# A change to a kernel

A Trainium2 kernel in raw Bass. Each change is traced through the code before it is run; then its result is given, and at the end why.

## The inputs

From the reference program:

~~~python
kernel_name = 'mk_gps_d1_gnn_r32_6e814c'
~~~

The reference program's inputs, by name, type and shape:

~~~text
x: float32 [3125, 256]
src: int32 [50000]
dst: int32 [50000]
L0_gnn_W: float32 [8, 256, 256]
L0_gnn_att_src: float32 [8, 256]
L0_gnn_att_dst: float32 [8, 256]
L0_gnn_bias_gat: float32 [8, 256]
L0_gnn_gate_weights: float32 [8]
L0_gnn_ln_gamma: float32 [256]
L0_gnn_ln_beta: float32 [256]
L0_gnn_Wo: float32 [256, 256]
L0_gnn_bo: float32 [256]
L0_mix_w_norm1: float32 [256]
L0_mix_w_qkv: float32 [256, 768]
L0_mix_w_out: float32 [256, 256]
L0_mix_b_out: float32 [256]
L0_mix_w_norm2: float32 [256]
L0_ffn_gate_w: float32 [256, 16]
L0_ffn_gate_b: float32 [16]
L0_ffn_w1: float32 [16, 256, 512]
L0_ffn_b1: float32 [16, 512]
L0_ffn_w2: float32 [16, 512, 256]
L0_ffn_b2: float32 [16, 256]
L0_ffn_gamma: float32 [256]
L0_ffn_beta: float32 [256]
~~~

## The kernel

This version passes the check below. Parts that the changes do not touch are left out, as marked.

~~~python
from contextlib import ExitStack
import concourse.bass as bass
from concourse import mybir
P = 128
N, D, H = 3125, 256, 8
KD = D // P
NT = -(-N // P)
NP = NT * P
LAST = N - (NT - 1) * P
NE = 50000
CHUNKS = -(-NE // P)
DW = P // H
WINDOWS = -(-N // DW)
STEPS = CHUNKS + WINDOWS - 1
G, HG = 16, 8
GROUPS = -(-STEPS // G)
SJ = -(-(GROUPS * G) // P)
SP_ = SJ * P
# ... lines 19 to 26 stand in the diff
HD = D // QH
E, F, FK = 16, 512, 512 // P
TILES = 2 * NP // P + E
SLOTS = TILES * P
PART = NP + P
REC = 2 * E + 4
LN_EPS, RMS_EPS, ATT_EPS = 1e-5, 1e-6, 1e-6
# ... lines 34 to 37 left out
AX = mybir.AxisListType
ds = bass.ds
class Count:
    def __init__(self, sem, n=1, base=0):
        self.sem, self.n, self.base = sem, n, base
# ... lines 43 to 48 left out
def wait(eng, count, t, k=None):
    v = count.at(t, k)
    if not isinstance(v, int) or v > 0:
        eng.wait_ge(count.sem, v)
def pipeline(eng, n, stages, U=2, extra=2, between=None):
# ... lines 54 to 57 left out
        for lag, stage in stages:
# ... lines 59 to 69 left out
        for lag, stage in stages:
# ... lines 71 to 73 left out
def tile(T, t, lo, hi):
    return T[:, t, lo:hi] if isinstance(t, int) else T[:, ds(t, 1), lo:hi].rearrange("p t f -> p (t f)")
def col(T, t, n=1):
    return T[:, t * n:t * n + n] if isinstance(t, int) else T[:, ds(t * n, n)]
def row(T, t):
    return T[t * P:(t + 1) * P, :] if isinstance(t, int) else T[ds(t * P, P), :]
def at_row(ap):
    return bass.IndirectOffsetOnAxis(ap=ap, axis=0)
class Line:
    def __init__(self, sem):
        self.sem, self.n = sem, 0
    def on(self, eng):
        self.eng = eng
        return self
    def do(self, ins):
        ins.then_inc(self.sem, 1)
        self.n += 1
        self.eng.wait_ge(self.sem, self.n)
class Loads:
    def __init__(self, sem):
        self.sem, self.n = sem, 0
    def expect(self, n):
        self.n += n
    def wait(self, eng, but=0):
        eng.wait_ge(self.sem, 16 * (self.n - but))
def build(nc, a, out):
    with ExitStack() as top:
        def dram(name, shape, dt=F32):
            return nc.dram_tensor(name, shape, dt, kind="Internal").ap()
        def sb(name, shape, dt=F32, ctx=top):
            return ctx.enter_context(nc.sbuf_tensor(name, shape, dt))
        def ps(ctx, name, shape=(P, 512)):
            return ctx.enter_context(nc.psum_tensor(name, list(shape), F32))
        def sem(name):
            return top.enter_context(nc.semaphore(name))
        node_rows = dram("node_rows", (NP, RW))
# ... lines 110 to 112 left out
        agg_rows = dram("agg_rows", (GROUPS * G, P, D))
        cst = sb("cst", [P, 4 * P + 16 + SJ + 2 * NT + 1 + HG * H + 2 * E + 2 * P + G + 1])
        ident, tri, ones, same_win = (cst[:, i * P:(i + 1) * P] for i in range(4))
# ... lines 116 to 127 left out
        eps = sb("eps", [P, 3])
# ... lines 129 to 133 left out
        qT = both_y.rearrange("p (k n) -> p k n", k=KD)
        y_all = both_y.rearrange("p (t f) -> p t f", f=D)
        node_ctx = ExitStack()
        xna = sb("xna", [P, NT, RW], ctx=node_ctx)
        ad = sb("ad", [P, NT, H], ctx=node_ctx)
        kvd = sb("kvd", [P, KD, P + 4], ctx=node_ctx)
        gw = sb("gw", [P, H], ctx=node_ctx)
# ... lines 141 to 146 stand in the diff
        s_gate = sem("s_gate")
        edge_ctx = ExitStack()
        srcT = sb("srcT", [P, CHUNKS], U32, edge_ctx)
        step_tab = sb("step_tab", [1, SP_ // G, TAB], I32, edge_ctx)
        free_at = sb("free_at", [1, FETCHES], I32, edge_ctx)
# ... lines 152 to 224 left out
                    def store(t, c, r):
                        wait(sp, a_sb, t)
                        sp.sem_inc(s_gate, 1)
                        wait(sp, copied, t)
                        sp.sem_inc(s_gate, 1)
                        sp.dma_start(row(node_rows, t), tile(xna, t, 0, RW)).then_inc(moves.sem, 16)
# ... lines 231 to 468 left out
        ad_step = dram("ad_step", (SP_, P))
        MW = HG * (H + 1)
        top_rows = dram("top_rows", (GROUPS * G, DW * MW + H + 1))
        with ExitStack() as ctx:
            gad = sb("gad", [P, SJ, P], ctx=ctx)
# ... lines 474 to 480 stand in the diff
            eqT = sb("eqT", [P, V2, 2, P], ctx=ctx)
            adb = sb("adb", [P, V2, 3 * P], ctx=ctx)
# ... lines 483 to 486 left out
            after = sb("after", [P, P], ctx=ctx)
# ... lines 488 to 499 left out
            acc = sb("acc", [P, V3, HG, D + 2], ctx=ctx)
# ... lines 501 to 507 left out
            o1 += SJ * DW + SP_
            mall, resetT = flat[:, o1:o1 + SP_], flat[:, o1 + SP_:o1 + 2 * SP_]
            mdT = flat[:, o1 + 2 * SP_:o1 + 4 * SP_].rearrange("p (j d i h) -> p j d i h", d=DW, i=2, h=H)
            pM, pS, pC = ps(ctx, "pM"), ps(ctx, "pS"), ps(ctx, "pC")
            pO = [ps(ctx, f"pO{i}") for i in range(PB)]
# ... lines 513 to 524 stand in the diff
            masks, eqT_ps, eqT_sb = qkv_ps.then(NT, 2), normed.then(NT), copied.then(NT)
            z_ps, z_low, z_sb, stat = elu_e.then(NT), Count(sem("z_low")), v_sb.then(NT), Count(sem("stat"), 9)
            lm_in, chain_ps, share, rs_ps = qk_sb.then(NT), a_sb.then(NT, 2), Count(sem("share"), 2), kv_done.then(NT)
            turned, p_in, tl_in = Count(sem("turned"), 2), Count(sem("p_in")), qT_ps.then(NT)
            td_in_ps, td_in = Count(sem("td_in_ps")), qT_sb.then(NT)
            pw_in, prod, acced, den_in = Count(sem("pw_in"), 2), Count(sem("prod"), G), Count(sem("acced"), G), Count(sem("den_in"))
            md_ps, md_sb = Count(sem("md_ps")), Count(sem("md_sb"))
            UPTO, CHAIN, AFTER, CARRY, TOP, LESS, SCALE, KEEP, LASTS = range(1, 10)
            def groups(stages):
                for tau in range(GROUPS + max(lag for lag, _ in stages)):
# ... lines 535 to 562 stand in the diff
                    dve.memset(dall[:, :], 0.0)
                    dve.memset(adb[:, :, :], 0.0)
                    line.do(dve.memset(co[:, 0:1], -BIG))
                    consts.wait(dve)
                    for k in range(KD):
                        ins = dve.tensor_scalar(betaR[:, k, :], ones, gam[:, 1, k:k + 1], None, ALU.mult)
# ... lines 569 to 627 left out
                        def stage(g):
                            wait(dve, p_in, g)
                            wait(dve, prod, g - 1, (i + 1) * HG)
                            s = slice(i * HG, (i + 1) * HG)
                            dve.tensor_tensor(pw[:, i, :, :].rearrange("p s (d h) -> p s d h", h=H), pexp[:, g % V2, s, :].unsqueeze(2).to_broadcast([P, HG, DW, H]),
                                              eq[:, g % V3, s, :].unsqueeze(3).to_broadcast([P, HG, DW, H]), ALU.mult).then_inc(pw_in.sem, 1)
                        return stage
                    def accumulate(s):
                        def stage(g):
# ... lines 637 to 641 left out
                            if n:
                                dve.wait_ge(acced.sem, n)
                            if s == 0:
                                wait(dve, stat, g, KEEP)
                            before = acc[:, k % V3, s % HG - 1, 0:D + 1] if s % HG else acc[:, (k - 1) % V3, HG - 1, 0:D + 1]
                            dve.scalar_tensor_tensor(out=acc[:, k % V3, s % HG, 0:D + 1], in0=before, scalar=rsc[:, g % V2, s:s + 1],
# ... lines 648 to 655 stand in the diff
                    dve.tensor_tensor(mm_.rearrange("p j (d h) -> p j d h", h=H), ml[:, :, :, 0:H], has.unsqueeze(3).to_broadcast([P, SJ, DW, H]), ALU.add).then_inc(md_sb.sem, 1)
                    line.do(dve.tensor_tensor(resetT, keepT, firstT[:, :], ALU.add))
                    line.do(dve.tensor_scalar(resetT, resetT, -1.0, BIG, ALU.add, ALU.mult))
                    wait(dve, md_ps, 0)
                    for j in range(2):
                        s = slice(j * 4 * P, min((j + 1) * 4 * P, SP_))
                        before = mall[:, 4 * P - 1:4 * P] if j else -BIG
                        ins = dve.tensor_tensor_scan(mall[:, s], resetT[:, s], pO[j][:, 0:s.stop - s.start], before, ALU.add, ALU.max)
# ... lines 664 to 674 left out
                def _(act):
# ... lines 676 to 707 left out
                    def last_flags(g):
                        wait(act, td_in_ps, g - V2)
                        act.activation(topl[:, g % V2, :, H], steps_of(lastT, g), ACT.Copy).then_inc(tl_in.sem, 1)
                    def copy_top(g):
# ... lines 712 to 714 left out
                        act.activation(topd[:, g % V2, :, :], td_ps.rearrange("p (i c) -> p i c", i=2), ACT.Copy).then_inc(td_in.sem, 1)
                    def keep_den(i):
                        def stage(g):
                            k = 2 * g + i
# ... lines 719 to 725 stand in the diff
                    for k in range(KD):
                        mm = pe.matmul(pO[0][:, 0:D], betaR[:, k, :], WoT[:, k, :], start=(k == 0), stop=(k == KD - 1))
                    mm.then_inc(cw_ps, 1)
                    pe.wait_ge(v_cw, 2)
                    def eq_turn(g):
# ... lines 731 to 735 left out
                    def scores(g):
# ... lines 737 to 767 left out
                    def product(lo, hi):
                        def stage(g):
                            for s in range(lo, hi):
                                n = g * G + s
                                if s % 4 == 0:
                                    at[:] = nc.values_load_multi_w_load_instructions(step_tab[0:1, g, s:s + 4], engines=(mybir.EngineType.PE,), min_val=0, max_val=RING - 1,
                                                                                  skip_runtime_bounds_check_because="a chunk's slot")[1]
                                    if s % HG == 0:
                                        wait(pe, pw_in, g, s // HG + 1)
                                        pe.sem_inc(s_gate, 1)
                                if n >= PB:
                                    pe.wait_ge(acced.sem, n - PB + 1)
                                    pe.sem_inc(s_gate, 1)
# ... lines 781 to 788 stand in the diff
                        mm = pe.transpose(pO[j // 4][:, j % 4 * P:(j % 4 + 1) * P], mm_[:, j, :], ident)
                    mm.then_inc(md_ps.sem, 1)
                    for i in (1, 0):
                        wait(pe, md_sb, 1 - i) if i == 0 else wait(pe, den_in, 2 * GROUPS - 1)
# ... lines 793 to 796 left out
                def _(sp):
                    sp.wait_ge(s_gad, 16 * SJ)
                    sp.dma_start(ad_step.rearrange("(j p) n -> p j n", p=P), gad[:, :, :]).then_inc(moves.sem, 16)
                    moves.wait(sp, 1)
                    sp.dma_start(adsd[:, :, :], ad_step.rearrange("(g s) (d h) -> (s d) g h", s=HG, h=H)).then_inc(moves.sem, 16)
                    sp.dma_start(bg[:, :, :], a["bias_gat"].partition_broadcast(P)).then_inc(consts.sem, 16)
                    sp.dma_start(WoT[:, :, :], a["WoT"].rearrange("(k p) n -> p k n", p=P)).then_inc(consts.sem, 16)
# ... lines 804 to 823 stand in the diff
                    for j in range(SJ):
# ... lines 825 to 831 stand in the diff
                    moves.wait(sp)
        edge_ctx.close()
        W = sb("W_again", [P, KD, H, D], ctx=node_ctx)
# ... lines 835 to 993 stand in the diff
            own = sb("own", [P, 2, H, D], ctx=ctx)
            aT = sb("aT", [P, 2, H * KD, P], ctx=ctx)
# ... lines 996 to 1013 left out
            pA = [ps(ctx, f"pa{i}") for i in range(4)]
            pW, pG, pX, pY = ps(ctx, "pW_"), ps(ctx, "pG_"), ps(ctx, "pX_"), ps(ctx, "pY_")
            consts.expect(3)
            s_AG, s_xo = [sem(f"s_AG{c}") for c in range(2)], [sem(f"s_xo{c}") for c in range(2)]
            lr_in, own_in, agg_in, aT_ps = Count(sem("lr_in")), Count(sem("own_in")), Count(sem("agg_in")), Count(sem("aT_ps"), 4)
# ... lines 1019 to 1024 stand in the diff
                return [Count(sem(name + "_sum")), Count(sem(name + "_mom"), 2), Count(sem(name + "_std")), Count(sem(name + "_inv")), Count(sem(name + "_out"))]
            r_sum, r_mom, r_std, r_inv, r_out = r_norm = norm_counts("res")
            y_sum, y_mom, y_std, y_inv, y_out = y_norm = norm_counts("y")
            with nc.Block() as block:
                @block.sync
                def _(sp):
                    sp.dma_start(betb[:, :], a["ffn_beta"].partition_broadcast(P)).then_inc(consts.sem, 16)
                    sp.dma_start(gtw[:, :, :], a["ffn_gate_w"].rearrange("(k p) n -> p k n", p=P)).then_inc(consts.sem, 16)
                    sp.dma_start(gtb[:, :], a["ffn_gate_b"].partition_broadcast(P)).then_inc(consts.sem, 16)
# ... lines 1034 to 1040 stand in the diff
                def _(pool):
                    def gather(t, c, r):
                        wait(pool, agg_in, t - 2)
                        pool.sem_inc(s_gate, 1)
                        pool.tensor_copy(lr[:, c:c + 1], col(last_row, t)).then_inc(lr_in.sem, 1)
                        wait(pool, lr_in, t)
                        pool.sem_inc(s_gate, 1)
                        pool.indirect_dma_start(AG[:, c, :, :].rearrange("p h f -> p (h f)"), None,
                                                agg_rows.rearrange("s (d h) f -> (s d) (h f)", h=H), at_row(lr[:, c:c + 1])).then_inc(s_AG[c], 16)
# ... lines 1050 to 1055 stand in the diff
                        wait(pool, y_sum, t)
                        if not isinstance(r, int) or r > 0:
                            pool.wait_ge(s_xo[c], r * 16)
                        pool.tensor_tensor(xo[:, c, :], tile(x2, t, 0, D), betb[:, :], ALU.add).then_inc(xo_in.sem, 1)
                    def move_y(t, c, r):
# ... lines 1061 to 1063 left out
                        pool.sem_inc(s_gate, 1)
                        pool.tensor_copy(ysc[:, c, :], tile(y_all, t, 0, D)).then_inc(y_moved.sem, 1)
                    def scatter(t, c, r):
                        wait(pool, placed, t)
                        wait(pool, y_moved, t)
# ... lines 1069 to 1075 stand in the diff
                def _(act):
                    def own_rows(t, c, r):
# ... lines 1078 to 1080 left out
                        for h in range(H):
                            ins = act.activation(own[:, c, h, :], tile(xna, t, 0, D), ACT.Copy, scale=al[:, 1, t, h:h + 1] if isinstance(t, int) else al[:, 1, ds(t, 1), h:h + 1].rearrange("p t h -> p (t h)"))
# ... lines 1083 to 1089 left out
                        def stage(t, c, r):
                            wait(act, counts[1], t)
                            act.activation(st[:, c, i, 7:8], st[:, c, i, 7:8], ACT.Sqrt, bias=eps[:, 0:1]).then_inc(counts[2].sem, 1)
# ... lines 1093 to 1165 left out
                def _(dve):
# ... lines 1167 to 1182 left out
                    def residual(t, c, r):
                        wait(dve, w_ps, t)
                        wait(dve, xg_in, t)
# ... lines 1186 to 1191 stand in the diff
                    def stats(i, counts):
                        def stage(t, c, r):
                            wait(dve, counts[0], t)
                            dve.sem_inc(s_gate, 1)
                            dve.bn_stats(st[:, c, i, 0:6], source(i, t, c)).then_inc(counts[1].sem, 1)
                        return stage
                    def moments(i, counts):
                        def stage(t, c, r):
                            wait(dve, counts[1], t, 1)
                            dve.sem_inc(s_gate, 1)
                            dve.bn_aggr(st[:, c, i, 6:8], st[:, c, i, 0:6]).then_inc(counts[1].sem, 1)
                        return stage
                    def inverse(i, counts):
                        def stage(t, c, r):
                            wait(dve, counts[2], t)
                            dve.reciprocal(st[:, c, i, 7:8], st[:, c, i, 7:8]).then_inc(counts[3].sem, 1)
# ... lines 1208 to 1266 left out
                    T, L = [(7, top(i)) for i in range(10)], [(8, place(i)) for i in range(5)]
# ... lines 1268 to 1283 left out
        T = sb("T", [P, NT, 2, E], ctx=experts_ctx)
# ... lines 1285 to 1310 left out
                def _(sp):
                    sp.dma_start(jn[:, :], a["tile_no"][:, :]).then_inc(consts.sem, 16)
                    sp.dma_start(b1[:, :, :], a["ffn_b1"][:, :, :]).then_inc(consts.sem, 16)
                    load_weights(sp, 0)
                    clear(sp, 0)
                    sp.dma_start(b2[:, :, :], a["ffn_b2"].partition_broadcast(P)).then_inc(b2_in, 16)
                    moves.wait(sp)
                @block.scalar
                def _(act):
                    clear(act, 1)
# ... lines 1321 to 1344 left out
                def _(pool):
                    pool.memset(zero[:, :], 0.0).then_inc(zero_in, 1)
# ... lines 1347 to 1399 left out
                    def turn(j, c, r):
                        pe.wait_ge(s_xe[c % S3], (nth(c, r, S3) + 1) * 16)
                        wait(pe, xeT_sb, j - 2)
                        for k in range(KD):
                            mm = pe.transpose(pX[c % 2][:, k * P:(k + 1) * P], xe[:, c % S3, k * P:(k + 1) * P], ident)
                        mm.then_inc(xeT_ps.sem, 1)
# ... lines 1406 to 1455 left out
                def _(pool):
                    def store(j, c, r):
                        wait(pool, ye_sb, j)
                        pool.sem_inc(s_gate, 1)
                        pool.dma_start(row(ys_rows, j), ye[:, c % 2, :]).then_inc(s_ye[c % 2], 16)
                    pipeline(pool, TILES, [(0, store)], U, S3)
                    for c in range(2):
                        pool.wait_ge(s_ye[c], 16 * (TILES // 2))
# ... lines 1464 to 1481 left out
                def _(pool):
                    for t in range(NT):
                        wait(pool, v_in, t - U)
                        for k in range(2):
                            pool.indirect_dma_start(g[:, t % U, k, :], None, ys_rows[:, :], at_row(slot[:, k, t:t + 1])).then_inc(s_g[t % U], 16)
                @block.scalar
                def _(act):
                    def std(t, c, r):
                        wait(act, v_mom, t)
                        act.activation(sf[:, c, 7:8], sf[:, c, 7:8], ACT.Sqrt, bias=eps[:, 0:1]).then_inc(v_sd.sem, 1)
                    pipeline(act, NT, [(0, std)], U, U)
# ... lines 1493 to 1515 left out
                    def scaled(t, c, r):
                        if not isinstance(t, int) or t >= 2:
                            dve.wait_ge(s_out[c % 2], nth(c, r) * 16)
                        wait(dve, v_mom, t)
                        dve.scalar_tensor_tensor(out=o[:, c % 2, :], in0=v[:, c, :], scalar=sf[:, c, 6:7], in1=gb[:, :], op0=ALU.subtract, op1=ALU.mult).then_inc(o_in.sem, 1)
# ... lines 1521 to 1532 left out
                    def store(t, c, r):
                        wait(sp, o_in, t)
                        sp.dma_start(row(out, t), o[:, c % 2, :]).then_inc(s_out[c % 2], 16)
# ... lines 1536 to 1581 left out
~~~

## The check

Each version is built for the chip and then run in the instruction-level simulator with its race detector on. The run must end, and the outputs must be finite and agree with the reference within bounds. A version can fail by a data race, a semaphore race, a deadlock, NaN or inf, wrong values, a read of memory that it has not written, or a refusal by the build. The simulator fills memory that was never written with NaN and refuses most reads of bytes that still belong to an earlier tile.

## Change 1, to the kernel above

~~~diff
--- before.py
+++ after.py
@@ -19,8 +19,10 @@
 ONE, AS = D, D + 1
 RW = 272
 DST_PAD = 4080
-RING, FETCH = 48, 4
+RING, FETCH = 40, 4
 FETCHES = -(-CHUNKS // FETCH)
+PARTS = 4
+HP = HG // PARTS
 TAB = 20
 BIG = 1e30
 QH = 8
@@ -141,6 +143,7 @@
         WoT = sb("WoT", [P, KD, D], ctx=node_ctx)
         gwb = sb("gwb", [P, D], ctx=node_ctx)
         bob = sb("bob", [P, D], ctx=node_ctx)
+        ms = sb("ms", [P, NT], ctx=node_ctx)
         v_chain = Line(sem("v_chain"))
         consts = Loads(sem("consts_loaded"))
         moves = Loads(sem("sp_moved"))
@@ -474,7 +477,7 @@
             adsd = sb("adsd", [P, SP_ // HG, H], ctx=ctx)
             s_gad = sem("s_gad")
             moves.expect(2)
-            V2, V3, PB = 2, 3, 5
+            V2, V3, PB = 2, 3, 4
             rows = sb("rows", [P, RING, RW], ctx=ctx)
             asb = sb("asb", [P, V2, G, H], ctx=ctx)
             eq = sb("eq", [P, V3, G, DW], ctx=ctx)
@@ -513,12 +516,23 @@
             eq_ps, z_ps_ = pM[:, 0:2 * P], pM[:, 2 * P:3 * P]
             ex_ps, tl_ps, td_ps = pS[:, 0:P], pS[:, P:2 * P], pS[:, 2 * P:2 * P + 2 * MW]
             rs_ps_, last_ps, car_ps = (pC[:, i * G:(i + 1) * G] for i in range(3))
-            banks = pO + [pM]
+            pX = ps(ctx, "pMix")
+            banks = pO + [pM, pX]
+            mix_rows = dram("mix_rows", (NP, D))
+            wo, mbo = sb("wo", [P, KD, D], ctx=ctx), sb("mix_bo", [1, D], ctx=ctx)
+            rz = sb("rz", [P, 2 * QH], ctx=ctx)
+            on = sb("on", [P, D], ctx=ctx)
+            onT = sb("onT", [P, KD, P], ctx=ctx)
+            sq = sb("sq", [P, D], ctx=ctx)
+            hx = sb("hx", [P, 2, D], ctx=ctx)
+            s_x2 = [sem(f"s_x2{c}") for c in range(2)]
+            num_ps, on_sb, onT_ps, onT_sb, h_ps = Count(sem("num_ps")), Count(sem("on_sb"), 3), Count(sem("onT_ps")), Count(sem("onT_sb")), Count(sem("h_ps"))
+            rms, mixed = Count(sem("rms")), Count(sem("mixed"))
             gam = sb("gam", [P, 2, KD], ctx=ctx)
             betaR = sb("betaR", [P, KD, P], ctx=ctx)
             v_cw, cw_ps = sem("v_cw"), sem("cw_ps")
-            consts.expect(5)
-            s_rows = [sem(f"s_rows{c}") for c in range(2)]
+            consts.expect(7)
+            s_rows = [sem(f"s_rows{c}") for c in range(4)]
             s_flg, s_top = [sem(f"s_flg{c}") for c in range(V2)], sem("s_top")
             s_agg = [sem(f"s_agg{c}") for c in range(V3)]
             fetched, as_in = sem("fetched"), Count(sem("as_in"))
@@ -535,28 +549,30 @@
                     for lag, stage in stages:
                         if 0 <= tau - lag < GROUPS:
                             stage(tau - lag)
+            def node_tile(stage):
+                return lambda t: stage(t) if t < NT else None
             def steps_of(T, g, n=1):
                 return T[:, g * G:(g + n) * G]
             def turns_of(k):
-                return 16 * (k // V3)
+                return PARTS * 16 * (k // V3)
             with nc.Block() as block:
                 @block.gpsimd
                 def _(pool):
                     for j in range(SJ):
                         pool.indirect_dma_start(gad[:, j, :], None, ad_rows.rearrange("(w d) h -> w (d h)", d=DW), at_row(rowc[:, 1, j:j + 1])).then_inc(s_gad, 16)
-                    def landed(q):
-                        pool.wait_ge(s_rows[q % len(s_rows)], 16 * FETCH * (q // len(s_rows)) + 16 * len(range(q * FETCH, min((q + 1) * FETCH, CHUNKS))))
-                        pool.sem_inc(fetched, len(range(q * FETCH, min((q + 1) * FETCH, CHUNKS))))
-                    for q in range(FETCHES):
-                        if q * FETCH >= RING:
-                            steps = pool.value_load(free_at[0:1, q:q + 1], min_val=1, max_val=GROUPS * G)
+                    def landed(k):
+                        pool.wait_ge(s_rows[k % len(s_rows)], 16 * (k // len(s_rows) + 1))
+                        pool.sem_inc(fetched, 1)
+                    for k in range(CHUNKS):
+                        if k >= len(s_rows):
+                            landed(k - len(s_rows))
+                        if k >= RING and k % FETCH == 0:
+                            steps = pool.value_load(free_at[0:1, k // FETCH:k // FETCH + 1], min_val=1, max_val=GROUPS * G)
                             pool.wait_ge(prod.sem, steps)
                             pool.sem_inc(s_gate, 1)
-                        for k in range(q * FETCH, min((q + 1) * FETCH, CHUNKS)):
-                            pool.indirect_dma_start(rows[:, k % RING, :], None, node_rows[:, :], at_row(srcT[:, k:k + 1])).then_inc(s_rows[q % len(s_rows)], 16)
-                        if q:
-                            landed(q - 1)
-                    landed(FETCHES - 1)
+                        pool.indirect_dma_start(rows[:, k % RING, :], None, node_rows[:, :], at_row(srcT[:, k:k + 1])).then_inc(s_rows[k % len(s_rows)], 16)
+                    for k in range(CHUNKS - len(s_rows), CHUNKS):
+                        landed(k)
                 @block.vector
                 def _(dve):
                     line = v_chain.on(dve)
@@ -648,8 +664,24 @@
                                                      in1=pO[n % PB][:, 0:D + 1], op0=ALU.mult, op1=ALU.add).then_inc(acced.sem, 1)
                         return 2, stage
                     add = [accumulate(s) for s in range(G)]
+                    z_of = pX[:, 0:KD * (P + 4)].rearrange("p (g n) -> p g n", g=KD)
+                    @node_tile
+                    def z_sum(t):
+                        wait(dve, num_ps, t)
+                        dve.tensor_scalar(rz[:, 0:QH].rearrange("p (g b) -> p g b", g=KD), z_of[:, :, P:P + 4], ATT_EPS, None, ALU.add).then_inc(on_sb.sem, 1)
+                    @node_tile
+                    def z_inverse(t):
+                        wait(dve, on_sb, t, 1)
+                        dve.reciprocal(rz[:, QH:2 * QH], rz[:, 0:QH]).then_inc(on_sb.sem, 1)
+                    @node_tile
+                    def divide(t):
+                        wait(dve, on_sb, t, 2)
+                        for g in range(KD):
+                            ins = dve.tensor_tensor(on[:, g * P:(g + 1) * P].rearrange("p (b m) -> p b m", m=HD), z_of[:, g, 0:P].rearrange("p (b m) -> p b m", m=HD),
+                                                    rz[:, QH + g * 4:QH + g * 4 + 4].unsqueeze(2).to_broadcast([P, 4, HD]), ALU.mult)
+                        ins.then_inc(on_sb.sem, 1)
                     groups([(2, spread(0)), (2, spread(1)), add[0], add[1], (1, leaky), (1, max_upto), add[2], add[3], (1, max_chain), (1, max_after), add[4], add[5],
-                            (1, max_carry), add[6], (1, max_top), (1, max_less), add[7], (0, mask_eq), add[8], (0, mask_ad), add[9], (1, old_scale), add[10],
+                            (1, max_carry), add[6], (1, max_top), (1, max_less), add[7], (0, z_sum), (0, mask_eq), (0, z_inverse), add[8], (0, divide), (0, mask_ad), add[9], (1, old_scale), add[10],
                             (1, old_keep), add[11], (1, top_lasts), *add[12:]])
                     dve.wait_ge(s_top, 16 * (GROUPS + SJ))
                     line.do(dve.tensor_scalar(has[:, :, :], ml[:, :, :, H], -1.0, BIG, ALU.add, ALU.mult))
@@ -719,7 +751,22 @@
                             wait(act, acced, g, (i + 1) * HG)
                             act.activation(dall[:, k * HG:(k + 1) * HG], acc[:, k % V3, :, D], ACT.Copy).then_inc(den_in.sem, 1)
                         return stage
-                    groups([(1, fifth), (1, last_flags), (1, last_max), (3, keep_den(0)), (3, keep_den(1)), (1, shrink), (1, exps), (0, copy_eq), (1, copy_top), (0, copy_as)])
+                    @node_tile
+                    def copy_on(t):
+                        wait(act, onT_ps, t)
+                        act.activation(onT[:, :, :], pX[:, 0:D].rearrange("p (k f) -> p k f", k=KD), ACT.Copy).then_inc(onT_sb.sem, 1)
+                    @node_tile
+                    def mean_square(t):
+                        wait(act, h_ps, t)
+                        wait(act, rms, t - 1)
+                        act.activation(sq[:, :], pX[:, 0:D], ACT.Square, scale=D ** -0.5, accum_out=ms[:, t:t + 1]).then_inc(rms.sem, 1)
+                    @node_tile
+                    def copy_h(t):
+                        if t >= 2:
+                            act.wait_ge(s_x2[t % 2], 16 * (t // 2))
+                        act.activation(hx[:, t % 2, :], pX[:, 0:D], ACT.Copy).then_inc(mixed.sem, 1)
+                    groups([(1, mean_square), (1, copy_h), (1, fifth), (1, last_flags), (1, last_max), (3, keep_den(0)), (3, keep_den(1)), (1, shrink), (1, exps), (0, copy_eq),
+                            (1, copy_top), (0, copy_on), (0, copy_as)])
                 @block.tensor
                 def _(pe):
                     pe.wait_ge(v_cw, 1)
@@ -781,8 +828,28 @@
                                 pe.matmul(pO[n % PB][:, 0:D + 1], pw[:, s // HG, s % HG, :], rows[:, ds(at[s % 4], 1), 0:D + 1].rearrange("p c f -> p (c f)"),
                                           start=True, stop=True).then_inc(prod.sem, 1)
                         return 2, stage
-                    groups([product(0, 2), (1, scores), product(2, 5), (1, last_heads), product(5, 7), (1, carries), product(7, 9), (1, turn_back), (0, eq_turn), product(9, 12),
-                            (1, shares), product(12, 14), (1, tops), product(14, 16)])
+                    consts.wait(pe)
+                    @node_tile
+                    def num(t):
+                        wait(pe, mixed, t - 1)
+                        for g in range(KD):
+                            mm = pe.matmul(pX[:, g * (P + 4):(g + 1) * (P + 4)], qT[:, g, t * P:(t + 1) * P], kvd[:, g, :], start=True, stop=True)
+                        mm.then_inc(num_ps.sem, 1)
+                    @node_tile
+                    def turn(t):
+                        wait(pe, on_sb, t)
+                        for k in range(KD):
+                            mm = pe.transpose(pX[:, k * P:(k + 1) * P], on[:, k * P:(k + 1) * P], ident)
+                        mm.then_inc(onT_ps.sem, 1)
+                    @node_tile
+                    def out_proj(t):
+                        wait(pe, onT_sb, t)
+                        for k in range(KD):
+                            pe.matmul(pX[:, 0:D], onT[:, k, :], wo[:, k, :], start=(k == 0), stop=False)
+                        pe.matmul(pX[:, 0:D], ones[0:1, :], mbo[0:1, :], start=False, stop=False)
+                        pe.matmul(pX[:, 0:D], ident, tile(xna, t, 0, D), start=False, stop=True).then_inc(h_ps.sem, 1)
+                    groups([(1, out_proj), product(0, 2), (1, scores), product(2, 5), (1, last_heads), (0, num), product(5, 7), (1, carries), product(7, 9), (1, turn_back), (0, eq_turn),
+                            product(9, 12), (1, shares), product(12, 14), (1, tops), (0, turn), product(14, 16)])
                     wait(pe, md_sb, 0)
                     wait(pe, acced, GROUPS - 1)
                     for j in range(SJ):
@@ -804,20 +871,30 @@
                     sp.dma_start(gam[:, 0, :], a["ln_gamma"][:, :]).then_inc(consts.sem, 16)
                     sp.dma_start(gam[:, 1, :], a["ln_beta"][:, :]).then_inc(consts.sem, 16)
                     sp.dma_start(bob[:, :], a["bo"].partition_broadcast(P)).then_inc(consts.sem, 16)
+                    sp.dma_start(wo[:, :, :], a["mix_w_out"].rearrange("(k p) n -> p k n", p=P)).then_inc(consts.sem, 16)
+                    sp.dma_start(mbo[:, :], a["mix_b_out"].partition_broadcast(1)).then_inc(consts.sem, 16)
+                    @node_tile
+                    def store_x2(t):
+                        wait(sp, mixed, t)
+                        sp.dma_start(row(mix_rows, t), hx[:, t % 2, :]).then_inc(s_x2[t % 2], 16)
                     def load_flags(g):
                         wait(sp, stat, g - V2, TOP)
                         sp.dma_start(flg[:, g % V2, :], flag_rows[g * G * H:(g + 1) * G * H, :]).then_inc(s_flg[g % V2], 16)
                     def store(i):
                         def stage(g):
                             k = 2 * g + i
-                            wait(sp, acced, g, (i + 1) * HG)
-                            sp.dma_start(agg_rows[k * HG:(k + 1) * HG, :, :].rearrange("s p f -> p s f"), acc[:, k % V3, :, 0:D]).then_inc(s_agg[k % V3], 16)
+                            for q in range(PARTS):
+                                wait(sp, acced, g, i * HG + (q + 1) * HP)
+                                sp.dma_start(agg_rows[k * HG + q * HP:k * HG + (q + 1) * HP, :, :].rearrange("s p f -> p s f"),
+                                             acc[:, k % V3, q * HP:(q + 1) * HP, 0:D]).then_inc(s_agg[k % V3], 16)
                         return stage
                     def store_top(g):
                         wait(sp, td_in, g)
                         by_half = top_rows.rearrange("(t s) w -> t (s w)", s=HG)[2 * g:2 * g + 2, 0:P * MW]
                         sp.dma_start(by_half.rearrange("i (p c) -> p i c", c=MW), topd[:, g % V2, :, :]).then_inc(s_top, 16)
-                    groups([(0, load_flags), (2, store(0)), (1, store_top), (2, store(1))])
+                    groups([(0, load_flags), (1, store_x2), (2, store(0)), (1, store_top), (2, store(1))])
+                    for c in range(2):
+                        sp.wait_ge(s_x2[c], 16 * len(range(c, NT, 2)))
                     tops = top_rows[:, 0:DW * MW].rearrange("n (d c) -> n d c", c=MW)[:, :, 0:H + 1]
                     sp.wait_ge(s_top, 16 * GROUPS)
                     wait(sp, prod, GROUPS - 1)
@@ -825,7 +902,7 @@
                         n = min(P, GROUPS * G - j * P)
                         sp.dma_start(ml[0:n, j, :, :], tops[j * P:j * P + n, :, :]).then_inc(s_top, 16)
                     for c in range(V3):
-                        sp.wait_ge(s_agg[c], 16 * len(range(c, 2 * GROUPS, V3)))
+                        sp.wait_ge(s_agg[c], PARTS * 16 * len(range(c, 2 * GROUPS, V3)))
                     wait(sp, md_sb, 3)
                     moves.expect(1)
                     sp.dma_start(md_rows.rearrange("(j p d) m -> p j (d m)", p=P, d=DW), mdT.rearrange("p j d i h -> p j (d i h)")).then_inc(moves.sem, 16)
@@ -835,159 +912,67 @@
         x2 = sb("x2", [P, NT, D], ctx=node_ctx)
         al = sb("al", [P, 2, NT, H], ctx=node_ctx)
         with ExitStack() as ctx:
-            U = 4
-            qs = sb("qs", [P, U, KD, P], ctx=ctx)
-            xt = sb("xt", [P, U, D], ctx=ctx)
-            wo = sb("wo", [P, KD, D], ctx=ctx)
-            bo_, wn2 = sb("mix_bo", [P, D], ctx=ctx), sb("wn2", [P, D], ctx=ctx)
-            rz = sb("rz", [P, 2, 2 * QH], ctx=ctx)
-            on = sb("on", [P, 2, D], ctx=ctx)
-            onT = sb("onT", [P, 2, KD, P], ctx=ctx)
-            nb = sb("nb", [P, 2, D], ctx=ctx)
-            hh = sb("hh", [P, 2, D], ctx=ctx)
-            sq = sb("sq", [P, D], ctx=ctx)
-            hw = sb("hw", [P, 2, D], ctx=ctx)
-            ms = sb("ms", [P, 2, 2], ctx=ctx)
             mdw = sb("mdw", [P, 2, DW * 2 * H], ctx=ctx)
+            HX = 5
+            hxs = sb("hxs", [P, NT, D], ctx=ctx)
+            wn2, hw = sb("wn2", [P, D], ctx=ctx), sb("hw", [P, 2, D], ctx=ctx)
+            s_hx, rms_in = [sem(f"s_hx{c}") for c in range(NT // HX)], sem("rms_in")
+            consts.expect(1)
             mdg = sb("mdg", [P, NT, 2, H], ctx=ctx)
             es = sb("es", [P, 4, NT, H], ctx=ctx)
             md_win = dram("md_win", (2 * P * DW, 2 * H))
-            pN = [ps(ctx, f"pN{c}") for c in range(2)]
-            pT = [ps(ctx, f"pnT{c}") for c in range(2)]
-            pH = [ps(ctx, f"pH{c}") for c in range(2)]
-            consts.expect(3)
-            s_q, s_xt = [sem(f"s_q{c}") for c in range(U)], [sem(f"s_xt{c}") for c in range(U)]
-            num_ps, on_sb, onT_ps, onT_sb, h_ps = Count(sem("num_ps")), Count(sem("on_sb"), 3), Count(sem("onT_ps")), Count(sem("onT_sb")), Count(sem("h_ps"))
-            h_sb, rms, hw_in, mixed = Count(sem("h_sb")), Count(sem("rms"), 2), Count(sem("hw_in")), Count(sem("mixed"), 3)
-            nb_in, xt_in = Count(sem("nb_in")), Count(sem("xt_in"))
             s_mdw, al_in, al_ex = sem("s_mdw"), sem("al_in"), sem("al_ex")
             with nc.Block() as block:
                 @block.sync
                 def _(sp):
-                    sp.dma_start(wo[:, :, :], a["mix_w_out"].rearrange("(k p) n -> p k n", p=P)).then_inc(consts.sem, 16)
-                    sp.dma_start(bo_[:, :], a["mix_b_out"].partition_broadcast(P)).then_inc(consts.sem, 16)
-                    sp.dma_start(wn2[:, :], a["mix_w_norm2"].partition_broadcast(P)).then_inc(consts.sem, 16)
                     for k in range(KD):
                         sp.dma_start(W[:, k, :, :], a["W"][:, k * P:(k + 1) * P, :].rearrange("h p d -> p h d")).then_inc(moves.sem, 16)
                     moves.expect(KD)
-                    def load_q(t, c, r):
-                        wait(sp, num_ps, t - U)
-                        sp.dma_start(qs[:, c, :, :], qT[:, :, t * P:(t + 1) * P] if isinstance(t, int) else qT[:, :, ds(t * P, P)]).then_inc(s_q[c], 16)
-                    def load_x(t, c, r):
-                        wait(sp, mixed, t - U)
-                        sp.dma_start(xt[:, c, :], row(a["x"], t)).then_inc(s_xt[c], 16)
-                    def by_node():
-                        sp.wait_ge(s_mdw, 32)
-                        sp.dma_start(md_win.rearrange("(j p d) m -> p j (d m)", p=P, d=DW), mdw[:, :, :]).then_inc(moves.sem, 16)
-                        moves.expect(1)
-                        moves.wait(sp)
-                        sp.dma_start(mdg[:, :, :, :], md_win[0:NP, :].rearrange("(t p) (i h) -> p t i h", p=P, h=H)).then_inc(moves.sem, 16)
-                        moves.expect(1)
-                    pipeline(sp, NT, [(0, load_q), (2, load_x)], U, U, by_node)
+                    sp.wait_ge(s_mdw, 32)
+                    sp.dma_start(md_win.rearrange("(j p d) m -> p j (d m)", p=P, d=DW), mdw[:, :, :]).then_inc(moves.sem, 16)
+                    moves.expect(1)
+                    moves.wait(sp)
+                    sp.dma_start(mdg[:, :, :, :], md_win[0:NP, :].rearrange("(t p) (i h) -> p t i h", p=P, h=H)).then_inc(moves.sem, 16)
+                    moves.expect(1)
                 @block.gpsimd
                 def _(pool):
                     for j in range(2):
                         pool.indirect_dma_start(mdw[:, j, :], None, md_rows.rearrange("(s d) m -> s (d m)", d=DW), at_row(last_step[:, j:j + 1])).then_inc(s_mdw, 16)
-                    consts.wait(pool)
-                    def biased(t, c, r):
-                        wait(pool, h_sb, t - 2)
-                        pool.tensor_tensor(nb[:, c % 2, :], tile(xna, t, 0, D), bo_[:, :], ALU.add).then_inc(nb_in.sem, 1)
-                    def with_bias(t, c, r):
-                        pool.wait_ge(s_xt[c], (r + 1) * 16)
-                        pool.tensor_tensor(xt[:, c, :], xt[:, c, :], bob[:, :], ALU.add).then_inc(xt_in.sem, 1)
-                    def scaled(t, c, r):
-                        wait(pool, h_sb, t)
-                        wait(pool, mixed, t - 2)
-                        pool.tensor_tensor(hw[:, c % 2, :], hh[:, c % 2, :], wn2[:, :], ALU.mult).then_inc(hw_in.sem, 1)
-                    pipeline(pool, NT, [(1, biased), (2, scaled), (2, with_bias)], U, U)
-                @block.tensor
-                def _(pe):
-                    consts.wait(pe)
-                    def num(t, c, r):
-                        pe.wait_ge(s_q[c], (r + 1) * 16)
-                        wait(pe, on_sb, t - 2)
-                        for g in range(KD):
-                            mm = pe.matmul(pN[c % 2][:, g * (P + 4):(g + 1) * (P + 4)], qs[:, c, g, :], kvd[:, g, :], start=True, stop=True)
-                        mm.then_inc(num_ps.sem, 1)
-                    def turn(t, c, r):
-                        wait(pe, on_sb, t)
-                        wait(pe, onT_sb, t - 2)
-                        for k in range(KD):
-                            mm = pe.transpose(pT[c % 2][:, k * P:(k + 1) * P], on[:, c % 2, k * P:(k + 1) * P], ident)
-                        mm.then_inc(onT_ps.sem, 1)
-                    def out_proj(t, c, r):
-                        wait(pe, onT_sb, t)
-                        wait(pe, h_sb, t - 2)
-                        for k in range(KD):
-                            mm = pe.matmul(pH[c % 2][:, 0:D], onT[:, c % 2, k, :], wo[:, k, :], start=(k == 0), stop=(k == KD - 1))
-                        mm.then_inc(h_ps.sem, 1)
-                    pipeline(pe, NT, [(0, num), (2, out_proj), (1, turn)], U, U)
                 @block.scalar
                 def _(act):
-                    def copy_t(t, c, r):
-                        wait(act, onT_ps, t)
-                        wait(act, h_ps, t - 2)
-                        act.activation(onT[:, c % 2, :, :], pT[c % 2][:, 0:D].rearrange("p (k f) -> p k f", k=KD), ACT.Copy).then_inc(onT_sb.sem, 1)
-                    def rms_of(t, c, r):
-                        wait(act, h_sb, t)
-                        wait(act, mixed, t - 2)
-                        wait(act, rms, t - 1)
-                        act.activation(sq[:, :], hh[:, c % 2, :], ACT.Square, accum_out=ms[:, c % 2, 0:1]).then_inc(rms.sem, 1)
-                        wait(act, rms, t, 1)
-                        act.activation(ms[:, c % 2, 1:2], ms[:, c % 2, 0:1], ACT.Sqrt, scale=1.0 / D, bias=eps[:, 1:2]).then_inc(rms.sem, 1)
-                    def weigh_loops():
-                        act.wait_ge(al_in, 1)
-                        act.activation(es[:, 2:4, :, :], es[:, 2:4, :, :], ACT.Exp).then_inc(al_ex, 1)
-                    pipeline(act, NT, [(2, rms_of), (1, copy_t)], U, U + 1, weigh_loops)
+                    act.dma_start(wn2[:, :], a["mix_w_norm2"].partition_broadcast(P)).then_inc(consts.sem, 16)
+                    for c in range(NT // HX):
+                        act.dma_start(hxs[:, c * HX:(c + 1) * HX, :], mix_rows[c * HX * P:(c + 1) * HX * P, :].rearrange("(t p) f -> p t f", p=P)).then_inc(s_hx[c], 16)
+                    act.activation(ms[:, :], ms[:, :], ACT.Sqrt, bias=eps[:, 1:2]).then_inc(rms_in, 1)
+                    act.wait_ge(al_in, 1)
+                    act.activation(es[:, 2:4, :, :], es[:, 2:4, :, :], ACT.Exp).then_inc(al_ex, 1)
                 @block.vector
                 def _(dve):
-                    z_of = lambda c: pN[c % 2][:, 0:KD * (P + 4)].rearrange("p (g n) -> p g n", g=KD)
-                    def z_sum(t, c, r):
-                        wait(dve, num_ps, t)
-                        wait(dve, onT_ps, t - 2)
-                        dve.tensor_scalar(rz[:, c % 2, 0:QH].rearrange("p (g b) -> p g b", g=KD), z_of(c)[:, :, P:P + 4], ATT_EPS, None, ALU.add).then_inc(on_sb.sem, 1)
-                    def z_inverse(t, c, r):
-                        wait(dve, on_sb, t, 1)
-                        dve.reciprocal(rz[:, c % 2, QH:2 * QH], rz[:, c % 2, 0:QH]).then_inc(on_sb.sem, 1)
-                    def divide(t, c, r):
-                        wait(dve, on_sb, t, 2)
-                        for g in range(KD):
-                            ins = dve.tensor_tensor(on[:, c % 2, g * P:(g + 1) * P].rearrange("p (b m) -> p b m", m=HD), z_of(c)[:, g, 0:P].rearrange("p (b m) -> p b m", m=HD),
-                                                    rz[:, c % 2, QH + g * 4:QH + g * 4 + 4].unsqueeze(2).to_broadcast([P, 4, HD]), ALU.mult)
-                        ins.then_inc(on_sb.sem, 1)
-                    def residual(t, c, r):
-                        wait(dve, h_ps, t)
-                        wait(dve, nb_in, t)
-                        wait(dve, hw_in, t - 2)
-                        wait(dve, rms, t - 2)
-                        dve.tensor_tensor(hh[:, c % 2, :], pH[c % 2][:, 0:D], nb[:, c % 2, :], ALU.add).then_inc(h_sb.sem, 1)
-                    def rms_inverse(t, c, r):
-                        wait(dve, rms, t)
-                        dve.reciprocal(ms[:, c % 2, 1:2], ms[:, c % 2, 1:2]).then_inc(mixed.sem, 1)
-                    def normed_sum(t, c, r):
-                        wait(dve, mixed, t, 1)
-                        wait(dve, hw_in, t)
-                        dve.scalar_tensor_tensor(out=hw[:, c % 2, :], in0=hw[:, c % 2, :], scalar=ms[:, c % 2, 1:2], in1=hh[:, c % 2, :], op0=ALU.mult, op1=ALU.add).then_inc(mixed.sem, 1)
-                    def with_x(t, c, r):
-                        wait(dve, mixed, t, 2)
-                        wait(dve, xt_in, t)
-                        dve.tensor_tensor(tile(x2, t, 0, D), hw[:, c % 2, :], xt[:, c, :], ALU.add).then_inc(mixed.sem, 1)
-                    def loops():
-                        line = v_chain.on(dve)
-                        moves.wait(dve)
-                        line.do(dve.tensor_tensor(es[:, 0, :, :], xna[:, :, AS:AS + H], ad[:, :, :], ALU.add))
-                        line.do(dve.scalar_tensor_tensor(out=es[:, 0, :, :], in0=es[:, 0, :, :], scalar=0.2, in1=es[:, 0, :, :], op0=ALU.mult, op1=ALU.max))
-                        line.do(dve.tensor_tensor(es[:, 1, :, :], es[:, 0, :, :], mdg[:, :, 0, :], ALU.max))
-                        dve.tensor_tensor(es[:, 2, :, :], mdg[:, :, 0, :], es[:, 1, :, :], ALU.subtract)
-                        dve.tensor_tensor(es[:, 3, :, :], es[:, 0, :, :], es[:, 1, :, :], ALU.subtract).then_inc(al_in, 1)
-                        dve.wait_ge(al_ex, 1)
-                        line.do(dve.tensor_tensor(es[:, 0, :, :], es[:, 2, :, :], mdg[:, :, 1, :], ALU.mult))
-                        line.do(dve.tensor_tensor(es[:, 0, :, :], es[:, 0, :, :], es[:, 3, :, :], ALU.add))
-                        line.do(dve.reciprocal(es[:, 1, :, :], es[:, 0, :, :]))
-                        line.do(dve.tensor_tensor(es[:, 1, :, :], es[:, 1, :, :], gw[:, :].unsqueeze(1).to_broadcast([P, NT, H]), ALU.mult))
-                        for i in range(2):
-                            line.do(dve.tensor_tensor(al[:, i, :, :], es[:, 1, :, :], es[:, 2 + i, :, :], ALU.mult))
-                    pipeline(dve, NT, [(0, z_sum), (4, rms_inverse), (0, z_inverse), (4, normed_sum), (0, divide), (4, with_x), (2, residual)], U, U, loops)
+                    line = v_chain.on(dve)
+                    dve.wait_ge(rms_in, 1)
+                    line.do(dve.reciprocal(ms[:, :], ms[:, :]))
+                    consts.wait(dve)
+                    def joined(lo, hi):
+                        for t in range(lo, hi):
+                            if t % HX == 0:
+                                dve.wait_ge(s_hx[t // HX], 16)
+                            line.do(dve.scalar_tensor_tensor(out=hw[:, t % 2, :], in0=hxs[:, t, :], scalar=ms[:, t:t + 1], in1=wn2[:, :], op0=ALU.mult, op1=ALU.mult))
+                            dve.tensor_tensor(tile(x2, t, 0, D), hxs[:, t, :], hw[:, t % 2, :], ALU.add)
+                    joined(0, 15)
+                    moves.wait(dve)
+                    line.do(dve.tensor_tensor(es[:, 0, :, :], xna[:, :, AS:AS + H], ad[:, :, :], ALU.add))
+                    line.do(dve.scalar_tensor_tensor(out=es[:, 0, :, :], in0=es[:, 0, :, :], scalar=0.2, in1=es[:, 0, :, :], op0=ALU.mult, op1=ALU.max))
+                    line.do(dve.tensor_tensor(es[:, 1, :, :], es[:, 0, :, :], mdg[:, :, 0, :], ALU.max))
+                    dve.tensor_tensor(es[:, 2, :, :], mdg[:, :, 0, :], es[:, 1, :, :], ALU.subtract)
+                    dve.tensor_tensor(es[:, 3, :, :], es[:, 0, :, :], es[:, 1, :, :], ALU.subtract).then_inc(al_in, 1)
+                    dve.wait_ge(al_ex, 1)
+                    line.do(dve.tensor_tensor(es[:, 0, :, :], es[:, 2, :, :], mdg[:, :, 1, :], ALU.mult))
+                    line.do(dve.tensor_tensor(es[:, 0, :, :], es[:, 0, :, :], es[:, 3, :, :], ALU.add))
+                    line.do(dve.reciprocal(es[:, 1, :, :], es[:, 0, :, :]))
+                    line.do(dve.tensor_tensor(es[:, 1, :, :], es[:, 1, :, :], gw[:, :].unsqueeze(1).to_broadcast([P, NT, H]), ALU.mult))
+                    for i in range(2):
+                        line.do(dve.tensor_tensor(al[:, i, :, :], es[:, 1, :, :], es[:, 2 + i, :, :], ALU.mult))
+                    joined(15, NT)
         with ExitStack() as ctx:
             lr = sb("lr", [P, 2], U32, ctx)
             AG = sb("AG", [P, 2, H, D], ctx=ctx)
@@ -1019,6 +1004,8 @@
             aT_a, aT_v, w_ps = Count(sem("aT_a"), 2), Count(sem("aT_v"), 2), Count(sem("w_ps"))
             nT_ps, nT_sb, g_ps, yT_ps, yT_sb = (Count(sem(n)) for n in ("nT_ps", "nT_sb", "g_ps", "yT_ps", "yT_sb"))
             s_scat = [sem(f"s_scat{c}") for c in range(2)]
+            xt = sb("xt", [P, 2, D], ctx=ctx)
+            s_xt, x_sum = [sem(f"s_xt{c}") for c in range(2)], Count(sem("x_sum"), 2)
             picked, rank_ps, placed, pick_kept, y_moved = Count(sem("picked"), 10), Count(sem("rank_ps")), Count(sem("placed"), 5), Count(sem("pick_kept")), Count(sem("y_moved"))
             lg_ps, lg_in, xg_in, xo_in, y_kept = (Count(sem(n)) for n in ("lg_ps", "lg_in", "xg_in", "xo_in", "y_kept"))
             def norm_counts(name):
@@ -1034,7 +1021,10 @@
                     def store(t, c, r):
                         wait(sp, xo_in, t)
                         sp.dma_start(row(x2_rows, t), xo[:, c, :]).then_inc(s_xo[c], 16)
-                    pipeline(sp, NT, [(0, store)])
+                    def load_x(t, c, r):
+                        wait(sp, x_sum, t - 2)
+                        sp.dma_start(xt[:, c, :], row(a["x"], t)).then_inc(s_xt[c], 16)
+                    pipeline(sp, NT, [(0, load_x), (8, store)])
                     for c in range(2):
                         sp.wait_ge(s_xo[c], 16 * len(range(c, NT, 2)))
                 @block.gpsimd
@@ -1050,6 +1040,12 @@
                     def with_bias(t, c, r):
                         wait(pool, r_sum, t - 2)
                         pool.tensor_tensor(xg[:, c, :], tile(xna, t, 0, D), gwb[:, :], ALU.add).then_inc(xg_in.sem, 1)
+                    def with_x(t, c, r):
+                        pool.wait_ge(s_xt[c], (r + 1) * 16)
+                        pool.tensor_tensor(xt[:, c, :], xt[:, c, :], bob[:, :], ALU.add).then_inc(x_sum.sem, 1)
+                        wait(pool, x_sum, t, 1)
+                        pool.sem_inc(s_gate, 1)
+                        pool.tensor_tensor(tile(x2, t, 0, D), tile(x2, t, 0, D), xt[:, c, :], ALU.add).then_inc(x_sum.sem, 1)
                     def with_beta(t, c, r):
                         if isinstance(t, int) and t == 0:
                             consts.wait(pool)
@@ -1069,7 +1065,7 @@
                         pool.sem_inc(s_gate, 1)
                         for k in range(2):
                             pool.indirect_dma_start(xs_rows[:, :], at_row(slot_x[:, c, k:k + 1]), ysc[:, c, :], None).then_inc(s_scat[c], 16)
-                    pipeline(pool, NT, [(0, gather), (3, with_bias), (6, with_beta), (7, move_y), (8, scatter)])
+                    pipeline(pool, NT, [(0, gather), (2, with_x), (3, with_bias), (6, with_beta), (7, move_y), (8, scatter)])
                     for c in range(2):
                         pool.wait_ge(s_scat[c], 32 * len(range(c, NT, 2)))
                 @block.scalar
@@ -1186,6 +1182,7 @@
                         wait(dve, nT_ps, t - 2)
                         dve.tensor_tensor(res[:, c, :], pW[:, 0:D], xg[:, c, :], ALU.add).then_inc(r_sum.sem, 1)
                     def node_out(t, c, r):
+                        wait(dve, x_sum, t)
                         wait(dve, g_ps, t)
                         dve.tensor_tensor(tile(x2, t, 0, D), pG[:, 0:D], tile(x2, t, 0, D), ALU.add).then_inc(y_sum.sem, 1)
                     source = lambda i, t, c: tile(x2, t, 0, D) if i else res[:, c, :]
~~~

### Trace

**Step 1. Inventory, in diff order.**
- Constants: `RING` 48 to 40; new `PARTS = 4`, `HP = 2`.
- Node context: `ms` [P, 25].
- `PB` 5 to 4; new PSUM tensor `pX`; `banks = pO + [pM, pX]`.
- New edge-block buffers `wo, mbo, rz, on, onT, sq, hx`, DRAM `mix_rows`, several counts, `consts.expect(7)`, four `s_rows`.
- `node_tile`; `turns_of` times `PARTS`; the Pool fetch loop goes per chunk.
- Vector: `z_sum, z_inverse, divide` in the group list. Scalar: `copy_on, mean_square, copy_h`. Tensor: `num, turn, out_proj`. Sync: `wo`/`mbo` loads, `store_x2`, aggregate stores in four parts.
- The mixing block shrinks to a reload of `mix_rows` into `hxs` and `joined`.
- Gather block: `xt`, `s_xt`, `x_sum`, `load_x`, `with_x`; `store` at lag 8; `node_out` waits `x_sum`.

**Step 2. Sizes.** N = 3125 gives NT = 25 and NP = 3200. CHUNKS = 391, WINDOWS = 196, STEPS = 586, GROUPS = 37, SJ = 5. PSUM: pM, pS, pC, four pO and pX make 8 banks, as many as exist. SBUF in the edge block: `rows` loses 8·272·4 = 8704 bytes. Added are wo 2048, mbo 1024, rz 64, on 1024, onT 1024, sq 1024, hx 2048 and ms 100, which is 8356. The block does not grow. The mixing block gains 25600 for `hxs` and drops about 20 KiB; with the edge context closed, the large visible residents (xna 27200, both_y, x2 and W) stay far below 208 KiB.

**Step 3. Is pX ever touched by two engines at once?** The PSUM page of the Trainium skill makes any two engines on one bank and quadrant an error, so the chain must be serial.
- `num(t)` waits `mixed` for t-1, writes columns 0:264, increments `num_ps`.
- `z_sum` waits that; `z_inverse` and `divide` follow; `divide`'s last instruction raises `on_sb` to 3(t+1).
- `turn` has `wait(pe, on_sb, t)`, all three.
- `copy_on` waits `onT_ps`; `out_proj` waits `onT_sb`.
- `mean_square` waits `h_ps`, `copy_h` follows on the same strict-FIFO queue and increments `mixed`.

Trip 0 waits for nothing and pX is fresh; trip 24 ends at tau 25. Every handover has a wait, and `on`, `onT`, `rz` ride on the same chain. `hx[t%2]` waits `16*(t//2)`: t=2 and 3 need 16, t=24 needs 192, matching the stores before.

**Step 4. Accumulate flags.** `num` uses start=True twice in one bank. The second clears bits, not data, and nothing accumulates afterwards, so the first half stands. `out_proj` starts at k=0, then adds k=1, the rank-one bias (`ones[0:1, :]` against `mbo[0:1, :]`) and `ident` against xna. That equals the old pH + xna + bo. The operands lie in SBUF and the output is 256 columns. `consts.wait(pe)` precedes the group list and counts both new loads. qT and kvd are filled in the block before the edges, so they already hold their data here.

**Step 5. Can the interleaving deadlock?** In tau, PE runs out_proj(tau-1) first. It needs `copy_on(tau-1)`, which sits in Scalar's previous tau and needs `turn(tau-1)`, earlier on PE. `mean_square(tau-1)` heads Scalar's list and needs only that out_proj. `num(tau)` comes before product 5; `z_sum` comes after add[7], so num is already issued. `turn` precedes product 14 and needs `divide`, after add[8], whose product 8 is issued. `keep_den(0)`, which add[8] may need in the same tau, follows only `mean_square`, `copy_h`, `fifth`, `last_flags` and `last_max` in Scalar's list. No cycle.

With PB = 4, product 8 waits add[4], which follows `max_chain` and `max_after`; formerly that wait stood at product 9, after `turn_back` and `eq_turn`. Whether `max_after` needs `turn_back` is in omitted lines. The printed order, `carries` and then `turn_back` on PE against `max_after` and then `max_carry` on Vector, gives no sign of such a need.

**Step 6. The ring of 40.** Before fetching chunk k (k % 4 == 0), Pool has landed through chunk k-4, then waits for the last step using chunks k-40 to k-37. A product of group g sits beside the lag-1 stages of g+1, so chunks through the end of g+1 may be needed. From step s that is at most 31 further steps, hence at most chunk k-37+31 = k-6. It has landed. copy_as(g) follows products of g-2, which need only chunks through g-1. The tables behind `step_tab` and `free_at` are built in omitted lines, presumably from `RING`.

Semaphores: `s_rows[k%4]` has one DMA in flight, since `landed(k-4)` precedes it; k=4 waits 16. The tail lands 387 to 390, so `fetched` reaches 391.

**Step 7. Aggregate stores.** Part q waits `acced` at i·8+2(q+1) and reads rows 2q and 2q+1, already written; Vector writes other rows. Each slot's turn adds 4·16 = 64, which `turns_of` and the final wait both use.

**Step 8. The mixing block.** `Square` with scale 1/16 sums to the mean of squares, so `Sqrt` with only the epsilon bias is right. The stores to `mix_rows` were awaited on both `s_x2` (208 and 192) before the block ended. `hw[t%2]` is rewritten after the line wait of t+1, issued behind the add of t on the FIFO. `joined(0, 15)` and `joined(15, NT)` cover five loads of five tiles. The moves count is complete when Vector waits, as Sync is traced first.

**Step 9. The gather block.** `x_sum` has two counts: xt + bob, then x2 + xt, with a wait between. `load_x(t)` waits the full pair of t-2. `node_out` waits the full pair of t before rewriting x2, and other printed readers follow `y_sum`. For deadlock at tau: load_x(tau) needs with_x(tau-2), which needs Pool past with_beta(tau-7), which needs store(tau-9), in Sync's previous tau. with_beta(tau-6) needs store(tau-8), after load_x(tau), and with_x stands before with_beta. It progresses. Slots agree.

**Step 10. Weighing.** No fault was found in printed lines. The riskiest access is the single bank pX shared by three engines; `wait(pe, mixed, t - 1)` closes its loop. Residual doubt lies in the unseen `banks` indices, the host tables and the tighter PB. The forecast is a pass.

Verdict before the run: it passes the check (chance of passing: 79 in 100).

### Result

The version passed the check. It also gave the right result on a Trainium2 chip.

## Why change 1 passed

A near version deadlocked:

~~~text
DeadlockException: Deadlock detected!
simulate(): machine quiescent with 8 timeline(s) still parked — deadlock:
  Core 0: SP waits for PL, PL waits for SP.
  The program has branches, so an instruction said to be still to come may never run.
  Core 0: SP is stuck at I-24595 (DMACopy, kernel.py:1023): xo_in (Sem216) is 0 and must be >= 1. PL I-24756 (TensorTensor, kernel.py:1055) would add 1, but comes 14 instructions after I-24733, where PL is stuck; 12 more instructions would add to it.
[cut]
~~~

From that version to this one:

~~~diff
--- before.py
+++ after.py
@@ -1025,5 +1025,5 @@
                         wait(sp, x_sum, t - 2)
                         sp.dma_start(xt[:, c, :], row(a["x"], t)).then_inc(s_xt[c], 16)
-                    pipeline(sp, NT, [(0, load_x), (2, store)])
+                    pipeline(sp, NT, [(0, load_x), (8, store)])
                     for c in range(2):
                         sp.wait_ge(s_xo[c], 16 * len(range(c, NT, 2)))
~~~

The delicate place is the cycle between Sync and Pool in the gather block. Both run their stages in list order on one queue, so a blocked `store` also holds back every later `load_x`.

Pool has `with_x` at lag 2 and `with_beta` at lag 6, so `with_beta` for tile 0 stands behind `with_x` for tiles 0 to 4. With `(2, store)`, Sync issues loads 0, 1 and 2 and then stops in `store` for tile 0 at `wait(sp, xo_in, t)`. Pool reaches `with_x` for tile 3 and likely stops at `pool.wait_ge(s_xt[c], (r + 1) * 16)`, since that load lies behind the blocked store. The message says `xo_in` is 0 where 1 is needed, and puts the Pool TensorTensor that would add to it 14 instructions past the stuck one.

`pipeline(sp, NT, [(0, load_x), (8, store)])` issues loads 0 to 8 before the store of tile 0. The opposite cycle also stays open: `load_x` for tile T needs Pool past `with_beta` for T-7, which needs the store of T-9, placed one trip earlier on Sync. By the printed lags, 4 to 8 work and 9 would close that cycle (not run). The rule comes from the code; the message shows only that a lag of 2 is too small.

The trace in hindsight. The forecast was right. Step 9 decided it: it followed `load_x(tau)` back to `store(tau-9)` "in Sync's previous tau", which is the upper limit on the lag. It did not write out the other direction, that a store waits on `xo_in` and so on four later tiles' loads; the near version failed there. 

Step 5 rested on left-out lines for `max_after`, step 6 on a presumed `RING` in the host tables, and step 10 left the `banks` indices open. The simulator's pass, and the right result on the chip, settle these for this version: no deadlock from `PB` 4, and no wrong ring slot or bank collision showed.

To carry over. When a load is put on the same in-order queue as a store, compute both limits on the store's lag: all loads that the store's producer stands behind must come first, and the stores that must precede the work the load itself waits for (here `with_x` of tile T-2) must not come after it.
